# A change to a kernel

A Trainium2 kernel in raw Bass. Each change is traced through the code before it is run; then its result is given, and at the end why.

## The inputs

From the reference program:

~~~python
kernel_name = 'mk_xattn_seq_d2_seqx_r4_93c8c7'
~~~

The reference program's inputs, by name, type and shape:

~~~text
x: float32 [4, 512, 320]
ctx_768: float32 [4, 1601, 192]
L0_xattn_n1_g: float32 [320]
L0_xattn_n1_b: float32 [320]
L0_xattn_q1: float32 [320, 320]
L0_xattn_k1: float32 [320, 320]
L0_xattn_v1: float32 [320, 320]
L0_xattn_o1_w: float32 [320, 320]
L0_xattn_o1_b: float32 [320]
L0_xattn_n2_g: float32 [320]
L0_xattn_n2_b: float32 [320]
L0_xattn_q2: float32 [320, 320]
L0_xattn_k2: float32 [192, 320]
L0_xattn_v2: float32 [192, 320]
L0_xattn_o2_w: float32 [320, 320]
L0_xattn_o2_b: float32 [320]
L0_xattn_n3_g: float32 [320]
L0_xattn_n3_b: float32 [320]
L0_xattn_ff_w1: float32 [320, 2560]
L0_xattn_ff_b1: float32 [2560]
L0_xattn_ff_w2: float32 [1280, 320]
L0_xattn_ff_b2: float32 [320]
L1_xattn_n1_g: float32 [320]
L1_xattn_n1_b: float32 [320]
L1_xattn_q1: float32 [320, 320]
L1_xattn_k1: float32 [320, 320]
L1_xattn_v1: float32 [320, 320]
L1_xattn_o1_w: float32 [320, 320]
L1_xattn_o1_b: float32 [320]
L1_xattn_n2_g: float32 [320]
L1_xattn_n2_b: float32 [320]
L1_xattn_q2: float32 [320, 320]
L1_xattn_k2: float32 [192, 320]
L1_xattn_v2: float32 [192, 320]
L1_xattn_o2_w: float32 [320, 320]
L1_xattn_o2_b: float32 [320]
L1_xattn_n3_g: float32 [320]
L1_xattn_n3_b: float32 [320]
L1_xattn_ff_w1: float32 [320, 2560]
L1_xattn_ff_b1: float32 [2560]
L1_xattn_ff_w2: float32 [1280, 320]
L1_xattn_ff_b2: float32 [320]
~~~

## The kernel

This version passes the check below. Parts that the changes do not touch are left out, as marked.

~~~python
# ... lines 1 to 3 stand in the diff
F32 = mybir.dt.float32
F32R = mybir.dt.float32r
ALU = mybir.AluOpType
ACT = mybir.ActivationFunctionType
AX_X = mybir.AxisListType.X
P = 128
B, T, D = 4, 512, 320
L = 2
J, C = 1601, 192
H, DH = 20, 16
F = 4 * D
EPS = 1e-5
HG = 4
G = H // HG
TT = T // P
KC = 3
DC = [(c * P, min(P, D - c * P)) for c in range(KC)]
CC = C // 2
JP = J + 1
JT = (J + P - 1) // P
# ... lines 24 to 32 stand in the diff
TC_CHUNKS = [(k, min(k + 4, JT)) for k in range(0, JT, 4)]
KEY_ROWS = {"S": [P] * TT, "C": [min(P, J - k * P) for k in range(JT)]}
UNITS = {"S": [(p, q, 0, 0, T) for p in range(HG // 2) for q in range(TT)],
         "C": [(p, q, c, n, cols) for p in range(HG // 2) for q in range(TT) for c, (n, cols) in enumerate(CHUNKS)]}
VALUE_FILLS = {"v2a": [(0, 8, k, min(k + 4, JT)) for k in range(0, JT, 4)],
               "v2b": [(8, H, k, min(k + 2, JT)) for k in range(0, JT, 2)]}
V2B_GROUP = 2
STAGE = {"t1": KC, "t2": KC, "t3": KC, "q1": KC, "k1": KC, "q2": KC, "v1": TT, "o1": TT, "o2": TT,
# ... lines 41 to 45 left out
def places(stage, i, first=0, last=None):
    return [(stage, i, f) for f in range(first, last if last is not None else STAGE.get(stage) or NO_FILL[stage])]
def mixed(main, others):
    at = [len(main) * (k + 1) // (len(others) + 1) for k in range(len(others))]
    out = []
    for k, place in enumerate(main):
        out += [o for o, a in zip(others, at) if a == k] + [place]
    return out + [o for o, a in zip(others, at) if a >= len(main)]
# ... lines 54 to 56 left out
def stages_beside(c, i):
    if c is None and i == 0:
        seq = (mixed(places("tc", 0), places("n1", 1)) + places("t1", 1) + places("q1", 1) + places("k1", 1)
               + places("k2", 0))
    elif c is None:
        seq = (places("v1", 1) + places("o1", 0) + mixed(places("v2a", 0), places("n2", 0)) + places("t2", 0)
# ... lines 63 to 78 stand in the diff
            first, rest = gate(c - 1, 3)
            seq += places("t3", c - 1) + places("g", c - 1) + [first] + rest
        behind = places("v2a", c + 1)
        if c + 3 < N:
            behind = mixed(behind[:2], places("n1", c + 3)) + behind[2:]
# ... lines 84 to 91 left out
        self.n, self.kind, self.i, self.g = n, kind, i, g
        self.rows, self.units = KEY_ROWS[kind], UNITS[kind]
        self.kt, self.keys = len(self.rows), T if kind == "S" else JP
        self.step0, self.unit0 = step0, unit0
        self.end = step0 + self.kt
        self.at, self.ring = at, n % RING
    def shares_keys(self, q):
        return self.at < q.at + q.keys and q.at < self.at + self.keys
RING = 3
KEY_COLUMNS = 2 * JP + T
GROUPS, PHASE_STEPS = [], []
_crosses = _selves = 0
for _c, _i in PHASES:
    _from = GROUPS[-1].end if GROUPS else 0
# ... lines 106 to 119 left out
LAST_OF = {(q.kind, q.i): q for q in GROUPS}
END_OF = {(q.kind, q.i, q.g): q.end for q in GROUPS}
OVER = {}
for _q in GROUPS:
    _over = [p.n for p in GROUPS[:_q.n] if p.n <= _q.n - RING or p.shares_keys(_q)]
    OVER[_q.n] = GROUPS[max(_over)] if _over else None
def shares(total, parts):
    return [total * (k + 1) // parts - total * k // parts for k in range(parts)]
BEATS = 4 * len(STEP)
BEATS_BEHIND = 20
FIRST_BEAT = -1
PLACES = {FIRST_BEAT: list(BEFORE)}
def deal(stretches, beats):
    count = sum(any(p[0] in STAGE for p in stretch) for stretch in stretches)
    k = 0
    for stretch in stretches:
        PLACES.setdefault(beats[min(k, count - 1) * len(beats) // count], []).extend(stretch)
        k += any(p[0] in STAGE for p in stretch)
for (_c, _i), (_from, _to) in zip(PHASES, PHASE_STEPS):
    _all = stages_beside(_c, _i)
    _odd = list(range(4 * _from + 1, 4 * _to, 2))
    if _c is None and _i == 0:
# ... lines 142 to 148 stand in the diff
ORDER = [p for beat in sorted(PLACES) for p in PLACES[beat]]
assert len(set(ORDER)) == len(ORDER) == N * (sum(STAGE.values()) + 3 * TT + 1) + L * NO_FILL["w"]
BEAT_OF = {p: beat for beat in PLACES for p in PLACES[beat]}
FILL, LN0, SPLIT, FILLS_BEFORE, SPLITS_BEFORE, STORED = {}, {}, {}, {}, {}, []
for _p in ORDER:
    FILLS_BEFORE[_p], SPLITS_BEFORE[_p] = len(FILL), len(SPLIT)
    _s, _i, _f = _p
    if _s in STAGE:
        FILL[_p] = len(FILL)
    if _s in LN_STAGES:
# ... lines 159 to 165 stand in the diff
USES = {"a": {"q1": "qkv1", "k1": "qkv1", "v1": "qkv1", "ff2": "ff_w2"}, "o1": {"o1": 0}, "o2": {"o2": 1},
        "q2": {"q2": 0}, "kv2": {"k2": 0, "v2a": 0, "v2b": 0}, "b": {"n1": 0, "n2": 1, "n3": 2}}
LOAD_PARTS = {"o1": 2 * HG, "o2": 2 * HG}
LOAD_BEHIND, LOADED = {}, {}
for _w, _of in USES.items():
    _held = _user = None
    _count = 0
    for _p in ORDER:
        _s, _i, _f = _p
        if _s in _of:
# ... lines 176 to 183 left out
for _q in GROUPS:
# ... lines 185 to 192 left out
    _from = max(_at + 5, _free, 0)
# ... lines 194 to 197 left out
    for _b, _n in zip(_beats, shares(len(_q.units), len(_beats))):
        UNITS_AT[_b] += _n
    TURN_AT[_beats[-1] + 3] = _q
# ... lines 201 to 208 stand in the diff
        def sb(name, shape, dt=F32):
            return es.enter_context(nc.sbuf_tensor(name, shape, dt))
        def sem(name):
            return es.enter_context(nc.semaphore(name))
# ... lines 213 to 219 left out
        gcol = sb("gcol", [P, L, 3, 2, KC])
        b1col = sb("b1col", [P, L, 2, FM])
        wsq = {"q1": w3[:, 0], "k1": w3[:, 1], "v1": w3[:, 2], "q2": w_q2}
        X = sb("X", [P, B, TT, D])
        hT = sb("hT", [P, KC, T])
# ... lines 225 to 239 stand in the diff
        uT = sb("uT", [P, FM * T])
        CT = uT[:, 0:JT * C].rearrange("p (k c) -> p k c", k=JT)
        WH = uT[:, 8 * T:10 * T].rearrange("p (a n) -> p a n", a=2)
        HN = uT[:, 5 * T:5 * T + TT * D].rearrange("p (t n) -> p t n", t=TT)
        raw = sb("raw", [P, KC, P])
        WS = sb("WS", [P, 2, 5, P], F32R)
        HS = sb("HS", [P, 2, KC, T], F32R)
        HS_flat = HS[:, :, :, :].rearrange("p s c n -> p (s c) n")
        identr = sb("identr", [P, P], F32R)
        ident = identr[:, :].bitcast(F32)
        minus_half = sb("minus_half", [P, TT])
        pd = [es.enter_context(nc.psum_tensor(f"pd{i}", [P, 2, 512], F32)) for i in range(2)]
# ... lines 252 to 262 stand in the diff
            return HS_flat[0:rows, 2 * (j % SPLIT_RING) + 1, 0:cols]
        def whole_tile(j, rows, cols):
            return WH[0:rows, j % 2, 0:cols]
        def values(q, k, m, h):
            head = q.g * HG + h
            alone = q.kind == "C" and head + 1 in (V2B_GROUP * HG, H)
            return V[q.kind][0:m, k * VROW + head * (DH + 1):][:, 0:DH + 1 if alone else 32]
# ... lines 270 to 277 stand in the diff
        ctx_in_sem = sem("ctx_loaded")
        raw_in = sem("raw_in")
        raw_high = sem("raw_high")
# ... lines 281 to 286 left out
        stored = [sem(f"stored{i}") for i in range(SPLIT_RING)]
        stats_done = sem("stats_done")
        mean_done = sem("mean_done")
        var_done = sem("var_done")
        rstd_done = sem("rstd_done")
# ... lines 292 to 298 stand in the diff
        turned = sem("turned")
        max_copied = sem("max_copied")
        score_ready = sem("score_ready")
# ... lines 302 to 317 stand in the diff
            return KEY_JOBS if stage == "k2" else ROW_JOBS
        def chunk_no(stage, i, m):
            return i * 2 * FM + (0 if stage == "g" else FM) + m
# ... lines 321 to 330 stand in the diff
        @block.sync
        def _(sp):
            def load_weights(which, what, l):
                if which == "a" and what == "qkv1":
                    sp.dma_start(w3, w["qkv1"][l]).then_inc(w_in["a"], 16)
                elif which == "a":
                    sp.dma_start(wff2, w["ff_w2"][l]).then_inc(w_in["a"], 16)
                elif which[0] == "o":
                    for h in range(HG):
                        for e in range(2):
                            to = 64 * e + DH * h
                            sp.dma_start(wo[to:to + DH, what, 0:KC - e, :], w["o"][l][32 * h:32 * h + DH, what, e::2, :]
                                         ).then_inc(w_in[which], 16)
                elif which == "q2":
                    sp.dma_start(w_q2[:, :, :], w["q2"][l]).then_inc(w_in["q2"], 16)
                elif which == "kv2":
                    sp.dma_start(w_kv2[:, :, :, :], w["kv2"][l]).then_inc(w_in["kv2"], 16)
                else:
                    sp.dma_start(brow[:, :], w["biases"][l:l + 1, what * D:(what + 1) * D].partition_broadcast(P)
                                 ).then_inc(w_in[which], 16)
            def load_context(i):
                full = (JT - 1) * P
                sp.dma_start(CT[:, 0:JT - 1, :], ctx_in[i % B, 0:full, :].rearrange("(t p) c -> p t c", p=P)
                             ).then_inc(ctx_in_sem, 16)
                sp.dma_start(CT[0:J - full, JT - 1, :], ctx_in[i % B, full:J, :]).then_inc(ctx_in_sem, 16)
            def load_chunk(cc):
# ... lines 357 to 359 left out
                if c == 0 and i % B == 0:
                    for own, count in stored_through(SPLIT["w", i // B, 2 * FM] + 1):
                        sp.wait_ge(own, count)
                sp.dma_start(WS[:, cc % 2, :, :].bitcast(F32), parts[i // B][c]).then_inc(parts_in[cc % 2], 16)
            def store_split(stage, i, f):
# ... lines 365 to 382 stand in the diff
                             ).then_inc(raw_in, 16)
            def beside(stage, i, f):
                if stage == "n3" and f == 0:
# ... lines 386 to 412 left out
            def stage_group(q):
                if OVER[q.n]:
                    sp.wait_ge(score_ready, HG * OVER[q.n].end)
                kinds = ("q1", "k1") if q.kind == "S" else ("q2", "k2")
# ... lines 417 to 521 stand in the diff
                pool.wait_ge(mean_done, at + 1)
                gp.tensor_scalar(rstd[:, no % 2, 0, t:t + 1], mv[:, no % 2, t, 1:2], EPS, None, ALU.add).then_inc(var_done, 1)
                pool.wait_ge(var_done, at + 1)
                gp.tensor_tensor(rstd[:, no % 2, 1, t:t + 1], rstd[:, no % 2, 0, t:t + 1], minus_half[:, 0:1], ALU.pow
                                 ).then_inc(rstd_done, 1)
                pool.wait_ge(rstd_done, at + 1)
                if t == 0 and FILLS_BEFORE[stage, i, t]:
                    pool.wait_ge(fill_ready, FILLS_BEFORE[stage, i, t])
                gp.tensor_scalar(HN[:, t, :], X[:, b, t, :], mv[:, no % 2, t, 0:1], rstd[:, no % 2, 1, t:t + 1],
                                 ALU.subtract, ALU.mult).then_inc(norm_done, 1)
# ... lines 532 to 534 left out
            def beside(stage, i, f):
                if stage in LN_STAGES:
                    normalise(stage, i, f)
                if stage in ("q1", "k1", "q2", "k2"):
                    j, (c, _, cols) = SPLIT[stage, i, f], jobs(stage)[f]
                    m = DC[c][1]
                    pool.wait_ge(fill_free, FILL[stage, i, f] + 1)
                    gp.tensor_tensor(low_tile(j, m, cols), whole_tile(j, m, cols), high_tile(j, m, cols).bitcast(F32),
                                     ALU.subtract).then_inc(low_done, 1)
                if stage == "w" and f:
                    j = SPLIT[stage, i, f]
                    pool.wait_ge(raw_high, 2 * FM * i + f)
                    gp.tensor_tensor(low_tile(j, P, KC * P), raw[:, :, :].rearrange("p k n -> p (k n)"),
                                     high_tile(j, P, KC * P).bitcast(F32), ALU.subtract).then_inc(low_done, 1)
                if stage == "t3":
                    m = DC[f][1]
                    pool.wait_ge(h_high, KC * i + f + 1)
# ... lines 552 to 564 stand in the diff
            act.wait_ge(small_in, 16 * 2 * L)
            def hold(j):
                if j >= SPLIT_RING:
                    act.wait_ge(stored[j % SPLIT_RING], STORED[j - SPLIT_RING])
            def beside(stage, i, f):
                l = i // B
                if stage == "gelu":
                    act.wait_ge(fill_free, filled("g", i))
                    for m in range(FM):
                        activation(uT[:, m * T:(m + 1) * T], uT[:, m * T:(m + 1) * T], ACT.Gelu).then_inc(gelu_done, 1)
# ... lines 575 to 598 left out
                elif stage in ("q1", "k1", "q2", "k2"):
# ... lines 600 to 605 left out
                    activation(whole_tile(j, m, cols), pf[0:m, 0:cols], ACT.Copy, scale=scale).then_inc(fill_free, 1)
                elif stage == "v1":
                    if f == 0 and i:
                        act.wait_ge(weighed, LAST_OF["S", i - 1].end)
                    copy(V["S"][:, f * VROW:(f + 1) * VROW].rearrange("p (h d) -> p h d", d=DH + 1)[:, :, 0:DH],
                         pf[:, 0:D].rearrange("p (h d) -> p h d", d=DH)).then_inc(fill_free, 1)
                elif stage in VALUE_FILLS:
                    h0, h1, k0, k1 = VALUE_FILLS[stage][f]
# ... lines 614 to 623 stand in the diff
                    n0, cols = k0 * P, min(J, k1 * P) - k0 * P
                    if k1 == JT:
                        copy(cT[:, c, J:JP], pf[0:CC, cols - 1:cols])
                    copy(cT[:, c, n0:n0 + cols], pf[0:CC, 0:cols]).then_inc(fill_free, 1)
                elif stage == "g":
                    activation(uT[:, f * T:(f + 1) * T], pf[:, :], ACT.Identity, bias=b1col[:, l, 1, f:f + 1]
                               ).then_inc(fill_free, 1)
            def exponentials(s, pair):
# ... lines 632 to 673 stand in the diff
                    dve.wait_ge(fill_free, filled("o1" if stage == "n2" else "o2", i))
                v.bn_stats(stats[:, t, :], X[:, b, t, :]).then_inc(stats_done, 1)
                if t == 0 and no >= 2:
                    dve.wait_ge(norm_done, TT * (no - 1))
                dve.wait_ge(stats_done, TT * no + t + 1)
                v.bn_aggr(mv[:, no % 2, t, :], stats[:, t, :]).then_inc(mean_done, 1)
            def beside(stage, i, f):
                l, b = i // B, i % B
                if stage in LN_STAGES:
                    measure(stage, i, f)
                if stage in ("o1", "o2", "ff2"):
                    s, no = {"o1": "n1", "o2": "n2", "ff2": "n3"}[stage], FILL[stage, i, f]
                    dve.wait_ge(bias_done, TT * LN0[s, i] + f + 1)
                    dve.wait_ge(fill_ready, no + 1)
                    v.tensor_tensor(X[:, b, f, :], pf[:, 0:D], X[:, b, f, :], ALU.add).then_inc(fill_free, 1)
                if stage == "a":
                    no, side = FILL[stage, i, f], uT[:, f * T:(f + 1) * T]
                    dve.wait_ge(gelu_done, FM * i + f + 1)
                    dve.wait_ge(fill_ready, no + 1)
                    v.scalar_tensor_tensor(side, pf[:, :], b1col[:, l, 0, f:f + 1], side, ALU.add, ALU.mult
                                           ).then_inc(fill_free, 1)
            def reduce(q, u):
                p, t, c, _, cols = q.units[u]
                no = q.unit0 + u
                dve.wait_ge(unit_ready, no + 1)
# ... lines 699 to 707 stand in the diff
                                ).then_inc(max_steps, 1)
                if q.n:
                    dve.wait_ge(turned, q.n)
                dve.wait_ge(max_steps, 3 * q.n + 1)
                high, low = MS[:, :, 0:97:32], MS[:, :, 1:98:32]
                v.tensor_copy(high, nm[:, :, :]).then_inc(max_steps, 1)
                dve.wait_ge(max_steps, 3 * q.n + 2)
# ... lines 715 to 723 stand in the diff
                    beside(*p)
                if beat == FIRST_BEAT:
                    for u in range(len(GROUPS[0].units)):
                        reduce(GROUPS[0], u)
                if beat in TURN_AT:
                    place_maxima(TURN_AT[beat])
# ... lines 730 to 737 stand in the diff
            pe.wait_ge(zeroed, ZEROED)
            pe.wait_ge(consts, CONSTS)
            pe.wait_ge(identr_set, 2)
            def turn_norm(stage, i, f):
                r, m = DC[f]
                for t in range(TT):
                    if f == 0:
                        pe.wait_ge(norm_done, TT * LN0["n" + stage[1], i] + t + 1)
                    ins = nc.tensor.transpose(pf[0:m, t * P:(t + 1) * P], HN[:, t, r:r + m], ident[:, :])
# ... lines 747 to 773 left out
            def cross_values(stage, i, f):
                pe.wait_ge(w_in["kv2"], LOADED["kv2", stage, i])
                h0, h1, k0, k1 = VALUE_FILLS[stage][f]
                for j in range(k0, k1):
                    m, to = KEY_ROWS["C"][j], (j - k0) * (h1 - h0) * DH
                    for k in range(2):
                        ins = mm(pf[0:m, to:to + (h1 - h0) * DH], cT[:, k, j * P:j * P + m],
                                 w_kv2[:, 1, k, h0 * DH:h1 * DH], start=k == 0, stop=k == 1)
                return ins
# ... lines 783 to 789 stand in the diff
                return ins
            def feed_forward(stage, i, m):
                cc = chunk_no(stage, i, m)
                if stage == "g" and m == 0:
                    pe.wait_ge(h_low, KC * (i + 1))
# ... lines 795 to 807 left out
            def beside(stage, i, f):
                if stage not in STAGE:
                    return
                if FILL[stage, i, f]:
                    pe.wait_ge(fill_free, FILL[stage, i, f])
                if stage in ("t1", "t2", "t3"):
                    ins = turn_norm(stage, i, f)
                elif stage in ("q1", "k1", "q2"):
                    ins = project(stage, i, f)
                elif stage == "v1":
                    ins = self_values(i, f)
                elif stage == "tc":
                    ins = turn_context(i, f)
                elif stage == "k2":
                    ins = cross_keys(i, f)
                elif stage in VALUE_FILLS:
                    ins = cross_values(stage, i, f)
                elif stage in ("o1", "o2"):
                    ins = project_out(stage, i, f)
                elif stage in ("g", "a"):
                    ins = feed_forward(stage, i, f)
                else:
                    ins = feed_back(i, f)
                ins.then_inc(fill_ready, 1)
# ... lines 832 to 839 stand in the diff
                    pe.wait_ge(unit_free, no - 1)
                for e in range(2):
                    keys, queries = score_rows(q, 2 * p + e, n0, cols)
                    ins = mm(pd[no % 2][:, e, 0:cols], queries[:, t * P:(t + 1) * P], keys, start=True, stop=True)
                ins.then_inc(unit_ready, 1)
            def turn_maxima(q):
                pe.wait_ge(max_steps, 3 * (q.n + 1))
                for t in range(TT):
                    ins = mm(pd[0][0:98, 0, t * P:(t + 1) * P], MS[:, t, :], identr[:, :], start=True, stop=True)
                ins.then_inc(turned, 1)
            def scores(s, pair):
                q, k = STEP[s]
# ... lines 852 to 863 stand in the diff
                if k == 0:
                    if q.n:
                        pe.wait_ge(sums_out, q.n)
                    if q.g == 0:
                        pe.wait_ge(fill_free, filled("v1" if q.kind == "S" else "v2a", q.i))
                    if q.g == V2B_GROUP and q.kind == "C":
                        pe.wait_ge(fill_free, filled("v2b", q.i))
                pe.wait_ge(score_free, HG * (s + 1))
                for h in range(HG):
                    own = values(q, k, m, h)
# ... lines 874 to 906 left out
    gains = np.stack([both(f"n{i + 1}_{k}") for i in range(3) for k in "gb"], axis=2)
# ... lines 908 to 928 left out
~~~

## The check

Each version is built for the chip and then run in the instruction-level simulator with its race detector on. The run must end, and the outputs must be finite and agree with the reference within bounds. A version can fail by a data race, a semaphore race, a deadlock, NaN or inf, wrong values, a read of memory that it has not written, or a refusal by the build. The simulator fills memory that was never written with NaN and refuses most reads of bytes that still belong to an earlier tile. The race detector takes semaphore waits and drains, with what follows from them, as order. Queue order serves between TensorE's matmuls and transposes, except in the row-tile case below; on another engine it does not order a compute instruction's write after an earlier compute instruction's read, whatever the distance. It also counts as data races, when nothing orders them, two engines on one PSUM bank and 32-partition quadrant, reads included; two matmuls from different row tiles of one tiling mode into one bank and quadrant; and two Pool instructions in which different Q7 cores both read or both write the same 16 partitions, the cores being counted from each operand's start partition. A wait on an engine's compute instruction covers its earlier compute instructions. Most reads of SBUF or PSUM bytes last written under another tensor's name are refused, padding included.

## Change 1, to the kernel above

~~~diff
--- before.py
+++ after.py
@@ -1,3 +1,4 @@
+import itertools
 from contextlib import ExitStack
 import concourse.bass as bass
 from concourse import mybir
@@ -24,9 +25,8 @@
 FM = F // P
 N = L * B
 STACK = {"q": (0, 1, 0), "k": (0, 0, 1)}
-STACK_ROW = (0, DH, 3 * DH)
-MAX_ROW = 2 * DH
 ROWS = 4 * DH
+DATA = 3 * DH
 SPLIT_RING = 3
 VROW = H * (DH + 1)
 CHUNKS = [(0, 402), (402, 400), (802, 400), (1202, 400)]
@@ -63,16 +63,18 @@
                + mixed(places("q2", 0), places("n1", 2)) + places("t1", 2) + places("q1", 2) + places("k1", 2))
     elif c == N - 1:
         first, rest = gate(c - 1, 3)
-        seq = places("v2b", c, 0, 3) + places("o2", c - 1) + mixed(places("v2b", c, 3), places("n3", c - 1))
-        seq += places("t3", c - 1)
+        seq = places("v2b", c) + mixed(places("o2", c - 1), []) + places("n3", c - 1) + places("t3", c - 1)
         seq += places("g", c - 1) + [first] + rest
     else:
         seq = places("v1", i) if i is not None else places("v2b", c)
-        seq += places("o1", c + 1) + (places("o2", c - 1) if c else [])
-        seq += places("v2b", c) if i is not None else []
-        seq += places("tc", c + 1)
-        seq += mixed(places("k2", c + 1, 0, 6), places("n2", c + 1)) + places("t2", c + 1)
-        seq += mixed(places("q2", c + 1), places("n3", c - 1) if c else []) + places("k2", c + 1, 6)
+        seq += (places("o2", c - 1) if c else []) + places("o1", c + 1)
+        cross = places("tc", c + 1)
+        if i is not None:
+            seq += mixed(places("v2b", c), places("n2", c + 1))
+        else:
+            seq, cross = seq + mixed(cross, places("n2", c + 1)), []
+        seq += places("t2", c + 1) + mixed(cross + places("q2", c + 1), places("n3", c - 1) if c else [])
+        seq += places("k2", c + 1)
         if c % B == 0:
             seq = mixed(seq, places("w", c // B))
         if c:
@@ -142,7 +144,7 @@
         deal(_all, _odd)
     elif _c is None:
         deal(_all[:TT], list(range(4 * _from + 4, 4 * _from + 8)))
-        deal(_all[TT:], [b for b in _odd if b > 4 * _from + 18])
+        deal(_all[TT:], [b for b in _odd if b > 4 * _from + 22])
     else:
         deal(_all, _odd[2::2])
 PLACES[BEATS + BEATS_BEHIND] = list(BEHIND)
@@ -159,7 +161,7 @@
         LN0.setdefault((_s, _i), len(LN0))
     if _s in SPLIT_STAGES and (_s != "w" or _f):
         SPLIT[_p] = len(SPLIT)
-        STORED.append(16 * (4 if _s == "w" else 3) + (STORED[-SPLIT_RING] if len(STORED) >= SPLIT_RING else 0))
+        STORED.append((32 if _s == "w" else 48) + (STORED[-SPLIT_RING] if len(STORED) >= SPLIT_RING else 0))
 LOWS_BEFORE = {p: sum(o[0] == "t3" for o in ORDER[:n]) for n, p in enumerate(ORDER) if p[0] in ("t1", "t2", "t3")}
 def filled(stage, i):
     return FILL[stage, i, STAGE[stage] - 1] + 1
@@ -201,8 +203,21 @@
     _free = _beats[-1] + 4
 UNITS_BEFORE = [len(GROUPS[0].units) + sum(UNITS_AT[:b]) for b in range(BEATS)]
 assert sum(UNITS_AT) + len(GROUPS[0].units) == len(UNIT)
-AFTER = {"copy": 5, "place": 5, "invert": 8, "store": 9, "spread": 11, "divide": 14, "move": 16}
+COPY, MOVE, INVERT, DIVIDE = 5, 6, (13, 15, 17, 19), 20
 ENDED = {4 * q.end: q for q in GROUPS}
+def ended(beat, behind):
+    return ENDED.get(beat - behind)
+def ended_slot(beat, behind):
+    q = ended(beat, behind)
+    return q if q and (q.g % 2 or q.g == G - 1) else None
+def slots_before(q):
+    return KC * q.i + q.g // 2
+def fills_at(beat):
+    return sum(p[0] in STAGE for p in PLACES.get(beat, []))
+LATE = {b for b in PLACES if 0 <= b < BEATS and b % 4 == 1 and fills_at(b) < 2 and not fills_at(b + 2)}
+def repeated(a, rows, row, times):
+    (pitch, partitions), free = a.ap[0], list(a.ap[1:])
+    return bass.AP(a.tensor, a.offset + row * pitch, [[rows * pitch, partitions // rows], [0, times]] + free)
 def blocks_kernel(nc, x, ctx_in, w, out):
     es = ExitStack()
     with es:
@@ -225,15 +240,14 @@
         stats = sb("stats", [P, TT, 6])
         mv = sb("mv", [P, 2, TT, 2])
         rstd = sb("rstd", [P, 2, 2, TT])
-        cT_all = sb("cT", [P, 2, JP])
-        cT, SUMS = cT_all[0:CC], cT_all[CC:P, 0, 0:P].rearrange("p (s n) -> p s n", s=2)
+        cT = sb("cT", [CC, 2, JP])
         OA = {"S": sb("OA1", [P, KC, T]), "C": sb("OA2", [P, KC, T])}
         V = {"S": sb("V1", [P, TT * VROW + DH]), "C": sb("V2", [P, JT * VROW + DH])}
         KS = sb("KS", [P, 2, KEY_COLUMNS], F32R)
         QS = sb("QS", [P, RING, 2, T], F32R)
         ET = sb("ET", [P, 2, HG, T])
-        OU = sb("OU", [P, 2, T])
-        SH = sb("SH", [P, T])
+        OU = sb("OU", [P, T])
+        DEN = {"S": sb("DEN1", [P, T]), "C": sb("DEN2", [P, T])}
         mx = sb("mx", [P, TT, HG, len(CHUNKS)])
         nm = sb("nm", [P, TT, HG])
         MS = sb("MS", [P, TT, 98], F32R)
@@ -252,11 +266,10 @@
         pr = [es.enter_context(nc.psum_tensor(f"pr{i}", [P, 512], F32)) for i in range(2)]
         po = es.enter_context(nc.psum_tensor("po", [P, 512], F32))
         pf = es.enter_context(nc.psum_tensor("pf", [P, 512], F32))
-        scr = {(k, i): nc.dram_tensor(f"scr_{k}_{i}", (H, ROWS, JP if k == "k2" else T), F32, kind="Internal").ap()
-               for k in ("q1", "k1", "q2", "k2") for i in range(2)}
+        scr = {(k, i): nc.dram_tensor(f"scr_{k}_{i}", (H, ROWS if k[0] == "q" else DATA, JP if k == "k2" else T), F32,
+                                      kind="Internal").ap() for k in ("q1", "k1", "q2", "k2") for i in range(2)}
         parts = [[nc.dram_tensor(f"parts_{l}_{c}", (P, 5, P), F32, kind="Internal").ap() for c in range(2 * FM)]
                  for l in range(L)]
-        inverses = nc.dram_tensor("inverses", (HG, T), F32, kind="Internal").ap()
         def high_tile(j, rows, cols):
             return HS_flat[0:rows, 2 * (j % SPLIT_RING), 0:cols]
         def low_tile(j, rows, cols):
@@ -270,8 +283,9 @@
         zeroed = sem("zeroed")
         consts = sem("consts")
         identr_set = sem("identr_set")
-        shares_set = sem("shares_set")
-        scratch_set = [sem(f"scratch_set{i}") for i in range(2)]
+        key_ones = sem("key_ones")
+        scratch_set = {(k, i): sem(f"scratch_set_{k}_{i}") for k in ("q1", "q2") for i in range(2)}
+        x_first = sem("x_first")
         x_in = sem("x_in")
         small_in = sem("small_in")
         w_in = {k: sem("w_in_" + k) for k in USES}
@@ -292,7 +306,7 @@
         norm_done = sem("norm_done")
         bias_done = sem("bias_done")
         gelu_done = sem("gelu_done")
-        staged = [[sem(f"staged{r}_{p}") for p in range(2)] for r in range(RING)]
+        staged = [sem(f"staged{r}") for r in range(RING)]
         unit_ready = sem("unit_ready")
         unit_free = sem("unit_free")
         max_steps = sem("max_steps")
@@ -302,16 +316,14 @@
         score_free = sem("score_free")
         weighed = sem("weighed")
         sums_out = sem("sums_out")
-        sums_placed = sem("sums_placed")
+        moved = sem("moved")
         inverted = sem("inverted")
-        inverse_stored = sem("inverse_stored")
-        inverse_spread = sem("inverse_spread")
-        divided = sem("divided")
-        moved = sem("moved")
+        divided = {k: sem("divided_" + k) for k in "SC"}
         x_stored = sem("x_stored")
         block = es.enter_context(nc.Block())
         ZEROED = 3
-        CONSTS = 5
+        MOVES = 16 * (HG + 1)
+        CONSTS = 4
         KEY_JOBS = [(c, n, cols) for n, cols in CHUNKS for c in range(KC)]
         ROW_JOBS = [(c, 0, T) for c in range(KC)]
         def jobs(stage):
@@ -321,10 +333,11 @@
         def chunk_fill(cc):
             i, c = divmod(cc, 2 * FM)
             return FILL["g" if c < FM else "a", i, c % FM]
-        def ended(what, beat):
-            return ENDED.get(beat - AFTER[what])
+        def slots_inverted(q):
+            return sum(p.g % 2 or p.g == G - 1 for p in GROUPS[:q.n])
         def score_rows(q, h, n0, cols):
-            rows, p = slice(64 * (h % 2), 64 * (h % 2) + ROWS), h // 2
+            p, e = divmod(h, 2)
+            rows = slice(ROWS * e, ROWS * e + ROWS)
             return KS[rows, p, q.at + n0:q.at + n0 + cols], QS[rows, q.ring, p, :]
         def stored_through(count):
             return [(stored[j % SPLIT_RING], STORED[j]) for j in range(max(count - SPLIT_RING, 0), count)]
@@ -365,18 +378,19 @@
                 j, (c, n0, cols) = SPLIT[stage, i, f], jobs(stage)[f]
                 r, m = DC[c]
                 sp.wait_ge(low_done, j + 1)
+                to = scr[stage, i % 2][r // DH:(r + m) // DH, :, n0:n0 + cols]
                 for s, part in enumerate(STACK[stage[0]]):
-                    tile = (low_tile if part else high_tile)(j, m, cols).bitcast(F32)
-                    sp.dma_start(scr[stage, i % 2][r // DH:(r + m) // DH, STACK_ROW[s]:STACK_ROW[s] + DH, n0:n0 + cols],
-                                 tile).then_inc(stored[j % SPLIT_RING], 16)
+                    row = to.shape[1] - DATA + s * DH
+                    sp.dma_start(to[:, row:row + DH, :], (low_tile if part else high_tile)(j, m, cols).bitcast(F32)
+                                 ).then_inc(stored[j % SPLIT_RING], 16)
             def store_parts(l, f):
                 j, to = SPLIT["w", l, f], parts[l][f - 1]
                 sp.wait_ge(low_done, j + 1)
-                for s, tile in enumerate((high_tile, low_tile)):
-                    sp.dma_start(to[:, 2 * s:2 * s + 2, :], tile(j, P, 2 * P).bitcast(F32).rearrange("p (k n) -> p k n", k=2)
-                                 ).then_inc(stored[j % SPLIT_RING], 16)
-                    sp.dma_start(to[64 * s:64 * s + 64, 4, :], tile(j, 64, KC * P)[:, 2 * P:].bitcast(F32)
-                                 ).then_inc(stored[j % SPLIT_RING], 16)
+                tiles = HS_flat[:, 2 * (j % SPLIT_RING):2 * (j % SPLIT_RING) + 2, 0:KC * P].bitcast(F32)
+                sp.dma_start(to[:, 0:4, :].rearrange("p (s k) n -> p s k n", s=2),
+                             tiles[:, :, 0:2 * P].rearrange("p s (k n) -> p s k n", k=2)).then_inc(stored[j % SPLIT_RING], 16)
+                sp.dma_start(to[:, 4, :].rearrange("(s p) n -> p s n", s=2), tiles[0:64, :, 2 * P:]
+                             ).then_inc(stored[j % SPLIT_RING], 16)
             def load_raw(l, f):
                 side, m = (1, f) if f < FM else (0, f - FM)
                 sp.dma_start(raw[:, :, :], w["ff_w1"][l, m].rearrange("p (c v n) -> p c v n", c=KC, v=2)[:, :, side, :]
@@ -417,105 +431,80 @@
                 for own, count in stored_through(max(SPLIT[k, q.i, STAGE[k] - 1] + 1 for k in kinds)):
                     sp.wait_ge(own, count)
                 qs, ks = (scr[k, q.i % 2] for k in kinds)
-                for p in range(2):
-                    h = q.g * HG + 2 * p
-                    sp.dma_start(KS[:, p, q.at:q.at + q.keys].bitcast(F32),
-                                 ks[h:h + 2].rearrange("e r n -> (e r) n")).then_inc(staged[q.ring][p], 16)
-                    sp.dma_start(QS[:, q.ring, p, :].bitcast(F32),
-                                 qs[h:h + 2].rearrange("e r n -> (e r) n")).then_inc(staged[q.ring][p], 16)
-            def place_sums(q):
+                if q.g == 0 and q.i < 2:
+                    sp.wait_ge(scratch_set[kinds[0], q.i], 16)
+                qs, ks = qs[q.g * HG:q.g * HG + HG], ks[q.g * HG:q.g * HG + HG]
+                for e in range(2):
+                    sp.dma_start(KS[ROWS * e + ROWS - DATA:ROWS * e + ROWS, :, q.at:q.at + q.keys].bitcast(F32),
+                                 ks.rearrange("(p e) r n -> r e p n", e=2)[:, e]).then_inc(staged[q.ring], 16)
+                sp.dma_start(QS[:, q.ring, :, :].bitcast(F32), qs.rearrange("(p e) r n -> (e r) p n", e=2)
+                             ).then_inc(staged[q.ring], 16)
+            def move_rows(q):
                 sp.wait_ge(sums_out, q.n + 1)
-                if q.n:
-                    sp.wait_ge(inverse_stored, 16 * q.n)
-                for h in range(HG):
-                    row = 32 * h + DH
-                    sp.dma_start(SUMS[8 * h:8 * h + 8, 0, :],
-                                 OU[row:row + 1, q.n % 2, :].rearrange("o (a n) -> o a n", a=8)
-                                 ).then_inc(sums_placed, 16)
-            def store_inverses(q):
-                sp.wait_ge(inverted, q.n + 1)
-                if q.n:
-                    sp.wait_ge(inverse_spread, 16 * HG * q.n)
-                sp.dma_start(inverses.rearrange("h (a n) -> (h a) n", n=64), SUMS[:, 1, :]).then_inc(inverse_stored, 16)
-            def spread_inverses(q):
-                sp.wait_ge(inverse_stored, 16 * (q.n + 1))
-                if q.n:
-                    sp.wait_ge(divided, q.n)
-                for h in range(HG):
-                    sp.dma_start(SH[32 * h:32 * h + DH, :], inverses[h:h + 1, :].partition_broadcast(DH)
-                                 ).then_inc(inverse_spread, 16)
-            def move_rows(q):
-                sp.wait_ge(divided, q.n + 1)
                 if q.i:
                     sp.wait_ge(fill_ready, filled("o1" if q.kind == "S" else "o2", q.i - 1))
+                if q.kind == "C" and q.i == 0 and q.g == 0:
+                    for own in scratch_set.values():
+                        sp.wait_ge(own, 16)
+                if slots_before(q):
+                    sp.wait_ge(divided[q.kind], slots_before(q))
+                to = slice(64 * (q.g % 2), 64 * (q.g % 2) + 64)
                 for h in range(HG):
-                    to = 64 * (q.g % 2) + DH * h
-                    sp.dma_start(OA[q.kind][to:to + DH, q.g // 2, :], OU[32 * h:32 * h + DH, q.n % 2, :]
-                                 ).then_inc(moved, 16)
-            for b in range(B):
-                sp.dma_start(X[:, b, :, :], x[b].rearrange("(t p) d -> p t d", p=P)).then_inc(x_in, 16)
-                if b == 0:
-                    for which, what, l in LOAD_BEHIND[None]:
-                        if which in ("a", "b"):
-                            load_weights(which, what, l)
-                    for l in range(L):
-                        sp.dma_start(gcol[:, l, :, :, :], w["gains"][l]).then_inc(small_in, 16)
-                        sp.dma_start(b1col[:, l, :, :], w["ff_b1"][l]).then_inc(small_in, 16)
-            sp.wait_ge(consts, CONSTS)
+                    sp.dma_start(OA[q.kind][to.start + DH * h:to.start + DH * h + DH, q.g // 2, :],
+                                 OU[32 * h:32 * h + DH, :]).then_inc(moved, 16)
+                sp.dma_start(DEN[q.kind][to, :], repeated(OU[:, :], 2 * DH, DH, DH)).then_inc(moved, 16)
+            def set_scratch(k, i):
+                sp.dma_start(scr[k, i][:, 0:ROWS - DATA, :].rearrange("h r n -> r h n"),
+                             DEN["C"][0:ROWS - DATA, :].rearrange("p (o n) -> p o n", o=1).to_broadcast([ROWS - DATA, H, T])
+                             ).then_inc(scratch_set[k, i], 16)
+            def load_x(b, own):
+                sp.dma_start(X[:, b, :, :], x[b].rearrange("(t p) d -> p t d", p=P)).then_inc(own, 16)
+            load_x(0, x_first)
+            for which, what, l in LOAD_BEHIND[None]:
+                if which in ("a", "b"):
+                    load_weights(which, what, l)
+            for l in range(L):
+                sp.dma_start(gcol[:, l, :, :, :], w["gains"][l]).then_inc(small_in, 16)
+                sp.dma_start(b1col[:, l, :, :], w["ff_b1"][l]).then_inc(small_in, 16)
             sp.wait_ge(zeroed, ZEROED)
-            for p in range(2):
-                for k in ("q", "k"):
-                    for which in ("1", "2"):
-                        to = scr[k + which, p]
-                        n = to.shape[2]
-                        ones = ET[0:2, :, :, :].rearrange("p (o a) h n -> p o (a h n)", o=1)
-                        zeros = ET[32:32 + DH, :, :, :].rearrange("p (o a) h n -> p o (a h n)", o=1)
-                        for r, src, rows in ((MAX_ROW, zeros, DH),) if k == "q" else (
-                                (MAX_ROW, ones, 2), (MAX_ROW + 2, zeros, DH - 2)):
-                            sp.dma_start(to[:, r:r + rows, :].rearrange("h r n -> r h n"),
-                                         src[0:rows, :, 0:n].to_broadcast([rows, H, n])).then_inc(scratch_set[p], 16)
-            for which, what, l in LOAD_BEHIND[None]:
-                if which not in ("a", "b"):
-                    load_weights(which, what, l)
-            load_context(0)
+            set_scratch("q1", 0)
             for beat in range(FIRST_BEAT, BEATS + BEATS_BEHIND + 1):
                 for p in PLACES.get(beat, []):
                     beside(*p)
-                if beat == FIRST_BEAT:
-                    for p in range(2):
-                        sp.wait_ge(scratch_set[p], 16 * 6)
                 for q in STAGE_AT.get(beat, []):
                     stage_group(q)
-                if ended("place", beat):
-                    place_sums(ended("place", beat))
-                if ended("store", beat):
-                    store_inverses(ended("store", beat))
-                if ended("spread", beat):
-                    spread_inverses(ended("spread", beat))
-                if ended("move", beat):
-                    move_rows(ended("move", beat))
+                if beat == FIRST_BEAT:
+                    load_context(0)
+                    load_x(1, x_in)
+                    for which, what, l in LOAD_BEHIND[None]:
+                        if which not in ("a", "b"):
+                            load_weights(which, what, l)
+                    set_scratch("q1", 1)
+                    for b in range(2, B):
+                        load_x(b, x_in)
+                    set_scratch("q2", 0)
+                    set_scratch("q2", 1)
+                if ended(beat, MOVE):
+                    move_rows(ended(beat, MOVE))
             sp.wait_ge(x_stored, 16 * B)
             for which, own in w_in.items():
                 sp.wait_ge(own, max(n for (k, _, _), n in LOADED.items() if k == which))
             sp.wait_ge(small_in, 16 * 2 * L)
-            sp.wait_ge(x_in, 16 * B)
+            sp.wait_ge(x_first, 16)
+            sp.wait_ge(x_in, 16 * (B - 1))
         @block.gpsimd
         def _(pool):
             gp = nc.gpsimd
-            gp.memset(ET[:, :, :, :], 0.0).then_inc(zeroed, 1)
+            gp.memset(DEN["C"][0:ROWS - DATA, :], 0.0).then_inc(zeroed, 1)
             gp.memset(hT[:, :, :], 0.0).then_inc(zeroed, 1)
             gp.memset(MS[:, :, :].bitcast(F32), 0.0).then_inc(zeroed, 1)
-            pool.wait_ge(zeroed, ZEROED)
-            gp.memset(ET[0:2, :, :, :], 1.0).then_inc(consts, 1)
             gp.memset(minus_half[:, :], -0.5).then_inc(consts, 1)
-            gp.memset(SH[:, 0:P], 0.0).then_inc(identr_set, 1)
+            gp.memset(DEN["S"][:, 0:P], 0.0).then_inc(identr_set, 1)
             pool.wait_ge(identr_set, 1)
-            gp.affine_select(out=SH[:, 0:P], in_=SH[:, 0:P], compare_op=ALU.not_equal, fill=1.0,
+            gp.affine_select(out=DEN["S"][:, 0:P], in_=DEN["S"][:, 0:P], compare_op=ALU.not_equal, fill=1.0,
                              base=0, pattern=[[-1, P]], channel_multiplier=1).then_inc(consts, 1)
             gp.memset(V["S"][:, :], 1.0).then_inc(consts, 1)
             gp.memset(V["C"][:, :], 1.0).then_inc(consts, 1)
-            pool.wait_ge(identr_set, 2)
-            gp.memset(SH[:, :], 1.0).then_inc(shares_set, 1)
             def normalise(stage, i, t):
                 no, b = LN0[stage, i], i % B
                 at = TT * no + t
@@ -552,13 +541,14 @@
                     gp.tensor_tensor(HS[0:m, 1, f, :], hT[0:m, f, :], HS[0:m, 0, f, :].bitcast(F32), ALU.subtract
                                      ).then_inc(h_low, 1)
             def divide(q):
-                pool.wait_ge(inverse_spread, 16 * HG * (q.n + 1))
-                gp.tensor_tensor(OU[:, q.n % 2, :], OU[:, q.n % 2, :], SH[:, :], ALU.mult).then_inc(divided, 1)
+                pool.wait_ge(inverted, len(INVERT) * (slots_inverted(q) + 1))
+                rows = OA[q.kind][0:64 * (q.g % 2) + 64, q.g // 2, :]
+                gp.tensor_tensor(rows, rows, DEN[q.kind][0:64 * (q.g % 2) + 64, :], ALU.mult).then_inc(divided[q.kind], 1)
             for beat in range(FIRST_BEAT, BEATS + BEATS_BEHIND + 1):
                 for p in PLACES.get(beat, []):
                     beside(*p)
-                if ended("divide", beat):
-                    divide(ended("divide", beat))
+                if ended_slot(beat, DIVIDE):
+                    divide(ended_slot(beat, DIVIDE))
         @block.scalar
         def _(act):
             copy, activation = nc.scalar.copy, nc.scalar.activation
@@ -614,10 +604,12 @@
                     if f == 0 and i:
                         act.wait_ge(weighed, END_OF["C", i - 1, V2B_GROUP - 1 if stage == "v2a" else G - 1])
                     heads = h1 - h0
-                    for k in range(k0, k1):
-                        m, from_ = KEY_ROWS["C"][k], (k - k0) * heads * DH
-                        ins = copy(V["C"][0:m, k * VROW:(k + 1) * VROW].rearrange("p (h d) -> p h d", d=DH + 1)[:, h0:h1, 0:DH],
-                                   pf[0:m, from_:from_ + heads * DH].rearrange("p (h d) -> p h d", d=DH))
+                    for m, tiles in itertools.groupby(range(k0, k1), key=lambda k: KEY_ROWS["C"][k]):
+                        tiles = list(tiles)
+                        k, n = tiles[0], len(tiles)
+                        to = V["C"][0:m, k * VROW:(k + n) * VROW].rearrange("p (k h d) -> p k h d", k=n, d=DH + 1)
+                        from_ = pf[0:m, (k - k0) * heads * DH:(k - k0 + n) * heads * DH]
+                        ins = copy(to[:, :, h0:h1, 0:DH], from_.rearrange("p (k h d) -> p k h d", k=n, d=DH))
                     ins.then_inc(fill_free, 1)
                 elif stage == "tc":
                     c, (k0, k1) = f // len(TC_CHUNKS), TC_CHUNKS[f % len(TC_CHUNKS)]
@@ -632,42 +624,47 @@
                 q, k = STEP[s]
                 if pair == 0 and s >= 2:
                     act.wait_ge(weighed, s - 1)
-                for h in (2 * pair, 2 * pair + 1):
-                    act.wait_ge(score_ready, HG * s + h + 1)
-                    activation(ET[0:q.rows[k], s % 2, h, :], pr[h % 2][0:q.rows[k], :], ACT.Exp).then_inc(score_free, 1)
+                for e in range(2):
+                    act.wait_ge(score_ready, HG * s + 2 * pair + e + 1)
+                    activation(ET[0:q.rows[k], s % 2, 2 * pair + e, :], pr[e][0:q.rows[k], :], ACT.Exp).then_inc(score_free, 1)
             def take_sums(q):
                 act.wait_ge(weighed, q.end)
-                if q.n >= 2:
-                    act.wait_ge(moved, 16 * HG * (q.n - 1))
-                copy(OU[:, q.n % 2, :], po[:, :]).then_inc(sums_out, 1)
+                if q.n:
+                    act.wait_ge(moved, MOVES * q.n)
+                copy(OU[:, :], po[:, :]).then_inc(sums_out, 1)
             def place_maxima(q):
                 act.wait_ge(turned, q.n + 1)
-                for h in (0, 1):
-                    row = 64 * h + MAX_ROW
-                    copy(QS[row:row + 2, q.ring, 0, :], pd[0][32 * h:32 * h + 2, 0, :]).then_inc(max_copied, 1)
+                for e in range(2):
+                    copy(QS[ROWS * e:ROWS * e + 2, q.ring, 0, :], pd[0][32 * e:32 * e + 2, 0, :]).then_inc(max_copied, 1)
             for beat in range(FIRST_BEAT, BEATS + BEATS_BEHIND + 1):
                 s, r = divmod(beat, 4)
-                for p in PLACES.get(beat, []):
+                for p in PLACES.get(beat, []) if beat not in LATE else []:
                     beside(*p)
                 if beat in TURN_AT:
                     place_maxima(TURN_AT[beat])
                 if r % 2 == 0 and 0 <= beat < BEATS:
                     exponentials(s, r // 2)
-                if beat == FIRST_BEAT:
-                    for p in range(2):
-                        act.wait_ge(scratch_set[p], 16 * 6)
-                if ended("copy", beat):
-                    take_sums(ended("copy", beat))
+                for p in PLACES[beat - 1] if beat - 1 in LATE else []:
+                    beside(*p)
+                if ended(beat, COPY):
+                    take_sums(ended(beat, COPY))
         @block.vector
         def _(dve):
             v = nc.vector
             dve.wait_ge(consts, CONSTS)
-            v.tensor_copy(identr[:, :], SH[:, 0:P]).then_inc(identr_set, 1)
+            v.tensor_copy(identr[:, :], DEN["S"][:, 0:P]).then_inc(identr_set, 1)
+            for e in range(2):
+                v.memset(KS[ROWS * e:ROWS * e + ROWS - DATA, :, :].bitcast(F32), 0.0).then_inc(key_ones, 1)
+            dve.wait_ge(key_ones, 2)
+            for e in range(2):
+                v.memset(KS[ROWS * e:ROWS * e + 2, :, :].bitcast(F32), 1.0).then_inc(key_ones, 1)
             def measure(stage, i, t):
                 no, b = LN0[stage, i], i % B
                 if t == 0 and stage == "n1":
-                    if i < B:
-                        dve.wait_ge(x_in, 16 * B)
+                    if i == 0:
+                        dve.wait_ge(x_first, 16)
+                    elif i < B:
+                        dve.wait_ge(x_in, 16 * (B - 1))
                     else:
                         dve.wait_ge(fill_free, filled("ff2", i - B))
                 elif t == 0:
@@ -699,9 +696,11 @@
                 v.reduce_max(mx[:, t, 2 * p:2 * p + 2, c], pd[no % 2][:, :, 0:cols], AX_X).then_inc(unit_free, 1)
                 if u == len(q.units) - 1:
                     minus_maxima(q)
-            def invert(q):
-                dve.wait_ge(sums_placed, 16 * HG * (q.n + 1))
-                v.reciprocal(SUMS[:, 1, :], SUMS[:, 0, :]).then_inc(inverted, 1)
+            def invert(q, part):
+                if part == 0:
+                    dve.wait_ge(moved, MOVES * (q.n + 1))
+                own = DEN[q.kind][0:64 * (q.g % 2) + 64, part * P:(part + 1) * P]
+                v.reciprocal(own, own).then_inc(inverted, 1)
             def minus_maxima(q):
                 dve.wait_ge(unit_free, q.unit0 + len(q.units))
                 v.tensor_reduce(nm[:, :, :], mx[:, :, :, 0:1 if q.kind == "S" else len(CHUNKS)], AX_X, ALU.max, negate=True
@@ -715,9 +714,8 @@
                 v.tensor_tensor(low, nm[:, :, :], high.bitcast(F32), ALU.subtract).then_inc(max_steps, 1)
             def place_maxima(q):
                 dve.wait_ge(turned, q.n + 1)
-                for h in (0, 1):
-                    row = 64 * h + MAX_ROW
-                    v.tensor_copy(QS[row:row + 2, q.ring, 1, :], pd[0][32 * (h + 2):32 * (h + 2) + 2, 0, :]
+                for e in range(2):
+                    v.tensor_copy(QS[ROWS * e:ROWS * e + 2, q.ring, 1, :], pd[0][32 * e + 64:32 * e + 66, 0, :]
                                   ).then_inc(max_copied, 1)
             for beat in range(FIRST_BEAT, BEATS + BEATS_BEHIND + 1):
                 for p in PLACES.get(beat, []):
@@ -730,8 +728,9 @@
                 if 0 <= beat < BEATS:
                     for no in range(UNITS_BEFORE[beat], UNITS_BEFORE[beat] + UNITS_AT[beat]):
                         reduce(*UNIT[no])
-                if ended("invert", beat):
-                    invert(ended("invert", beat))
+                for part, behind in enumerate(INVERT):
+                    if ended_slot(beat, behind):
+                        invert(ended_slot(beat, behind), part)
         @block.tensor
         def _(pe):
             mm = nc.tensor.matmul
@@ -783,7 +782,7 @@
             def project_out(stage, i, t):
                 kind, which = ("S", 0) if stage == "o1" else ("C", 1)
                 pe.wait_ge(w_in[stage], LOADED[stage, stage, i])
-                pe.wait_ge(moved, 16 * HG * (LAST_OF[kind, i].n + 1))
+                pe.wait_ge(divided[kind], KC * (i + 1))
                 for k, (_, m) in enumerate(DC):
                     ins = mm(pf[:, 0:D], OA[kind][0:m, k, t * P:(t + 1) * P], wo[0:m, which, k, :],
                              start=k == 0, stop=k == KC - 1)
@@ -832,8 +831,10 @@
             def unit(q, u):
                 p, t, _, n0, cols = q.units[u]
                 no = q.unit0 + u
-                if u == 0 or q.units[u - 1][0] != p:
-                    pe.wait_ge(staged[q.ring][p], 32 * (q.n // RING + 1))
+                if u == 0:
+                    pe.wait_ge(staged[q.ring], 48 * (q.n // RING + 1))
+                if no == 0:
+                    pe.wait_ge(key_ones, 4)
                 if u == 0 and q.n:
                     pe.wait_ge(max_copied, HG * q.n)
                 if no >= 2:
@@ -852,12 +853,12 @@
                 m = q.rows[k]
                 if k == 0 and pair == 0:
                     pe.wait_ge(max_copied, HG * (q.n + 1))
-                for h in (2 * pair, 2 * pair + 1):
-                    no = HG * s + h
+                for e in range(2):
+                    no = HG * s + 2 * pair + e
                     if no >= 2:
                         pe.wait_ge(score_free, no - 1)
-                    keys, queries = score_rows(q, h, k * P, m)
-                    mm(pr[h % 2][0:m, :], keys, queries, start=True, stop=True).then_inc(score_ready, 1)
+                    keys, queries = score_rows(q, 2 * pair + e, k * P, m)
+                    mm(pr[e][0:m, :], keys, queries, start=True, stop=True).then_inc(score_ready, 1)
             def weigh(s):
                 q, k = STEP[s]
                 m = q.rows[k]
~~~

### Trace

1. Hunks in order.
 - Import of `itertools`.
 - `STACK_ROW`/`MAX_ROW` go and `DATA = 48` comes: score rows become 2 maxima rows, 14 zero rows, then 48 data rows.
 - `stages_beside`: order of `o1`, `o2`, `v2b`, `tc`, `n2`, `n3`, `k2`.
 - The None phase's remainder starts later, 18 to 22.
 - `STORED` for "w" is 32 instead of 64.
 - `AFTER` becomes `COPY, MOVE, INVERT, DIVIDE = 5, 6, (13, 15, 17, 19), 20`; `LATE` and `repeated` are new.
 - Buffers: `cT` is its own tensor, `OU` is single, `DEN` replaces `SH` and `SUMS`.
 - Key scratch has 48 rows; `inverses` goes.
 - Semaphores: `key_ones`, a `scratch_set` per query scratch, `x_first`, one `staged` per ring slot, `divided` per kind; `CONSTS` is 4.
 - SP: scratch stores, part stores, group staging, `move_rows`, start-up loads.
 - Pool: memsets, `divide` on `OA`.
 - ACT: merged V2 copies, `take_sums`, late places.
 - DVE: key memsets, `invert` in four parts.
 - PE: waits on `divided`, `staged`, `key_ones`.

2. Score rows. `store_split` puts q parts at rows `64 - 48 + 16*s` = 16, 32, 48 and k parts at 0, 16, 32 of its 48-row scratch. `stage_group` loads k to KS partitions 16..63 and 80..127. KS rows 0..15 and 64..79 are cleared, then two rows set to 1.0 after `dve.wait_ge(key_ones, 2)`. PE waits `key_ones` 4 at `no == 0`. QS arrives whole, its first 16 rows zero from `set_scratch`, so the units see no maxima. `place_maxima` then writes rows 0..1 and 64..65, legal starts. Three DMAs give 48 per staging, matching `48 * (q.n // RING + 1)`. The reading is complete and the dimensions agree.

3. Zero source. `DEN["C"][0:16]` is cleared by Pool with `zeroed`; SP waits 3. Before the first C move rewrites it, `for own in scratch_set.values(): sp.wait_ge(own, 16)` covers all four readers. Closed by that line.

4. `store_parts`. `tiles` takes entries `2*(j % 3)` and the next one, high and low. The two DMAs have shapes [128,2,2,128] and [64,2,128] on both sides and give 32 together, as `STORED` says. Consistent.

5. Identity scratch. `DEN["S"][:, 0:P]` is cleared, selected, then read by DVE into `identr`. Could the first S move overwrite it early? PE waits `identr_set` 2 before any matmul, and `move_rows` waits `sums_out`, which ACT raises after PE's weighing. Ordered. Pool has four `consts` increments: `minus_half`, the select and two V memsets, equal to `CONSTS = 4`.

6. Sums. `take_sums` writes single `OU` after `act.wait_ge(moved, MOVES * q.n)`; each move is four row DMAs plus one `DEN` DMA, 80 in all. `repeated(OU, 32, 16, 16)` yields dims [32 rows, 4], [0, 16], [1, 512] from row 16: row 32h+16, sixteen times each. The partition step sits in dim 0, where the Trainium skill says a DMA takes partitions, and a source may repeat. Destination rows 16h+d match `OA`.

7. Slots. Groups g = 1, 3, 4 close slots, three per (kind, i), so `KC*i + g//2` is 0,0,1,1,2 for i = 0. `invert` waits for the group's move, does four parts, and `divide` waits `4 * (slots_inverted(q) + 1)`. Group ends lie at least 16 beats apart, so the parts (13 to 19) do not interleave. `project_out` wants `KC * (i + 1)`. Counts agree.

8. V2 copies. Tiles of equal height merge; the last height is 65 and stands alone. Destination [m, n, heads, 16] steps by 340 and 17; source columns are at most 4·8·16 = 512. `ins` is the last copy, and a wait on it covers earlier ones. Legal.

9. `LATE` places on ACT. A beat of residue 1 with under two fills and none two beats on is run after the next beat's exponentials. Could an ACT copy wait on scores that need that copy? PE needs `fill_free` only before its next fill, not at b+2. Placement details of units and of a same-beat gelu are left out, so no fault is claimed.

10. Ordinary phases and `DIVIDE`. The None phase deals its remainder to odd beats above 22, later than divide at 20. In other phases `o2` and `o1` come after four `v1` or seven `v2b` fills; stretch counts depend on left-out lines.

11. The tail. `BEATS_BEHIND = 20` is unchanged, and `PLACES[BEATS + BEATS_BEHIND] = list(BEHIND)`. The last group ends at step `len(STEP)`, so `ENDED` holds it at key `BEATS`, and `ended_slot(beat, 20)` fires at beat BEATS + 20. That is exactly the beat of `BEHIND`. Formerly divide came at 14 and move at 16, before it. Which comes first on Pool? The loop reads `for p in PLACES.get(beat, []): beside(*p)` and only then `if ended_slot(beat, DIVIDE): divide(...)`.

12. Contents of `BEHIND`. Its definition is left out, but the last phase (`c == N - 1`) emits only `o2`, `n3`, `t3`, `g` of c-1, and the assertion on `ORDER` demands every `o2` and `n3` for all N = 8. Hence `o2` and `n3` of i = 7 must lie in `BEHIND`: its attention is finished only by the last C group.

13. Following the waits with i = 7.
 - Pool, beat BEATS+20: `normalise("n3", 7, 0)` does `pool.wait_ge(mean_done, at + 1)`.
 - DVE: `measure` for n3, t = 0 first does `dve.wait_ge(fill_free, filled("o2", 7))`, and its own o2 additions wait `fill_ready`.
 - PE: `project_out("o2", 7, 0)` does `pe.wait_ge(divided["C"], KC * 8)`, that is 24.
 - Increment 24 is the divide for g = 4 of C 7, which stands behind `normalise` on Pool's queue. Only 23 have come: groups g = 1 and 3 were divided at earlier beats.
 Pool waits on DVE, DVE on PE, PE on Pool. No other line increments `divided["C"]`. DVE's inversions at +13 to +19 do finish, so nothing else breaks the circle.

14. Weighing. Memory rows, counts and operand shapes hold up on the printed lines. The cycle in step 13 is independent of timing: every schedule reaches it at the tail, where the final divide is issued behind a wait that needs it. An earlier phase stall cannot be excluded, but it would be the same class. The forecast is a run that never ends.

Verdict before the run: it deadlocks (chance of passing: 5 in 100).

### Result

The version deadlocked.

~~~text
DeadlockException: Deadlock detected!
simulate(): machine quiescent with 20 timeline(s) still parked — deadlock:
  Core 0: PE waits for PL, PL waits for DVE, DVE waits for PE.
  Core 0: PE is stuck at I-36376 (Matmult, kernel.py:787): divided_C (Sem152) is 23 and must be >= 24. PL I-4012 (TensorTensor, kernel.py:546) would add 1, but comes 24 instructions after I-3969, where PL is stuck.
  Core 0: PL is stuck at I-3969 (TensorScalarPtr, kernel.py:512): mean_done (Sem131) is 92 and must be >= 93. DVE I-17566 (BNStatsAggregate, kernel.py:676) would add 1, but comes 9 instructions after I-17552, where DVE is stuck; 3 more instructions would add to it.
  Core 0: DVE is stuck at I-17552 (TensorTensor, kernel.py:685): fill_ready (Sem124) is 649 and must be >= 650. PE I-36378 (Matmult, kernel.py:787) would add 1, but comes 2 instructions after I-36376, where PE is stuck; 
~~~

## Trying a fix

Step 13 names this cycle: `divided_C` is 23 of 24, `mean_done` 92 of 93, `fill_ready` 649 of 650. `DIVIDE = 20` meets `BEATS_BEHIND = 20`, and Pool runs places first. `BEHIND` must follow that beat; moving it leaves ordinary beats alone.

~~~diff
--- before.py
+++ after.py
@@ -129,5 +129,5 @@
     return [total * (k + 1) // parts - total * k // parts for k in range(parts)]
 BEATS = 4 * len(STEP)
-BEATS_BEHIND = 20
+BEATS_BEHIND = 21
 FIRST_BEAT = -1
 PLACES = {FIRST_BEAT: list(BEFORE)}
~~~

The last divide is issued at `BEATS + 20`, before the places now at `BEATS + 21`; its inversions, ending at +19, precede it too. `mean_done` 92 is 4 * 23, so 23 of the 24 layer norms had been measured and earlier phases got through. Counts and storage stay the same. The risk is a hidden race or wrong value in the final feed-forward, or a left-out line that likely depends on `BEATS_BEHIND`; both seem small. Chance of passing: 88 in 100.

The patched version passed the check.

The passing run bears out that the deadlock came from `BEHIND` standing ahead of the final `divide` on the same beat; the patched version was not run on a chip. The patch cures the fault and keeps all of change 1, at the price of one more loop beat. The cause's "`BEHIND` must follow that beat" is too strong: calling `divide` ahead of `beside` in Pool's loop should also serve, though it was not run, since the last inversion is issued at +19.

## Why change 1 failed

An engine issues its queue in order, so an instruction of the same queue that a wait needs, directly or through other engines, has to stand ahead of that wait, not behind it. Pool's loop puts a beat's places before its `divide`. Before change 1 the `AFTER` table protected these lines: divide at 14 and move at 16 both preceded the tail. A chip would hang too (not run), since the Trainium skill (TensorE: Matmul & The Clock Gate) gives GpSimdE a strict FIFO queue and the waits form a cycle.

The trace in hindsight. The forecast was right. Steps 11 to 13 decided it. The message confirms the waits on `mean_done`, `fill_ready` and `divided`, but does not name the `fill_free` wait in `measure`, since DVE is stuck before it.

Step 9, "PE needs `fill_free` only before its next fill", is false: `weigh` also waits on it at k == 0, as in `filled("v1" ...)`.

Step 12, the last phase "emits only `o2`, `n3`, `t3`, `g` of c-1", is false: it also emits `places("v2b", c)` and the `gate(c - 1, 3)` stages. The inference about i = 7 stands.

Steps 9, 10 and 12 rested partly on left-out lines, among them the definition of `BEHIND`. The patched version's pass settles that `LATE` placement and the earlier phases do not stall in the simulator.

To carry over. When a change delays a per-group step by a beat offset, compare the last group's offset with the beat of the tail work that waits on it, directly or through other engines, and check which of the two the engine's loop issues first when the beats are equal.
